# A change to a kernel

A Trainium2 kernel in raw Bass. Each change is traced through the code before it is run; then its result is given, and at the end why.

## The inputs

The reference program's inputs, by name, type and shape:

~~~text
x: float32 [16, 128, 128]
cond_64: float32 [16, 64]
mask_BxS_bf1: bool [16, 128]
L0_cond_wt: float32 [8, 128]
L0_cond_wg: float32 [8, 64]
L0_cond_w_gate: float32 [8, 128, 64]
L0_cond_w_up: float32 [8, 128, 64]
L0_cond_w_down: float32 [8, 64, 128]
L0_cond_sw_gate: float32 [128, 128]
L0_cond_sw_up: float32 [128, 128]
L0_cond_sw_down: float32 [128, 128]
L1_cond_g_norm: float32 [128]
L1_cond_Wq: float32 [128, 1024]
L1_cond_Wkv: float32 [128, 128]
L1_cond_q_scale: float32 [64]
L1_cond_k_scale: float32 [64]
L1_cond_null_attn_bias: float32 [16]
L1_cond_w0: float32 [1, 128]
L1_cond_b0: float32 [128]
L1_cond_g0: float32 [128]
L1_cond_w1: float32 [128, 128]
L1_cond_b1: float32 [128]
L1_cond_g1: float32 [128]
L1_cond_w2: float32 [128, 16]
L1_cond_b2: float32 [16]
L1_cond_Wout: float32 [1024, 128]
L1_cond_g_out: float32 [128]
~~~

## The kernel

This version passes the check below. Parts that the changes do not touch are left out, as marked.

~~~python
from contextlib import ExitStack
import numpy as np
import concourse.bass as bass
from concourse import mybir
F32 = mybir.dt.float32
BF16 = mybir.dt.bfloat16
F16 = mybir.dt.float16
U8 = mybir.dt.uint8
ALU = mybir.AluOpType
ACT = mybir.ActivationFunctionType
AX = mybir.AxisListType
B, T, H = 16, 128, 128
E, M = 8, 64
NH, D = 16, 64
EC = E * M // 128
MC = EC + 1
GB = 4
NG = B // GB
GT = GB * T
HG = 4
HGS = NH // HG
PAIRS = NH // 2
LN_EPS = 1e-5
NEG = -1e30
NORM_MIN = 1e-12
NORM_SCALE = 256.0
SLOPE = 0.01
REL = 2 * T - 1
C_IDENT, C_RANK, C_POS = 0, 128, 128 + B * E
C_FLIP, C_NSEL = C_POS + 1, C_POS + 129
CONST = C_NSEL + PAIRS * NH
C_FIRST, C_LAST = slice(0, C_FLIP), slice(C_FLIP, CONST)
ROWS = 6 * H + 2 * NH + 3 * D
def head_view(ap, g):
    v = ap.rearrange("p (G i r) -> p G r i", G=NH // 8, r=2)
    return v[:, g // 2, g % 2, :]
def build(nc, a, out):
    ctx = ExitStack()
    with ctx:
        def sb(name, shape, dt=F32):
            return ctx.enter_context(nc.sbuf_tensor(name, shape, dt))
        def psum(name, shape, dt=F32):
            return ctx.enter_context(nc.psum_tensor(name, shape, dt))
        def sem(name):
            return ctx.enter_context(nc.semaphore(name))
        const = sb("const", [128, CONST])
        ident, flip = const[:, C_IDENT:C_IDENT + 128], const[:, C_FLIP:C_FLIP + 128]
# ... lines 48 to 53 left out
        ones = sb("ones", [128, 128])
        zrow = sb("zrow", [1, GT], BF16)
        wg = sb("wg", [128, MC, 128])
        wu = sb("wu", [128, MC, 128])
        wd = sb("wd", [128, MC, 128])
        wq = sb("wq", [128, NH * D])
        wkvn = sb("wkvn", [128, NH + 2 * D])
# ... lines 61 to 64 left out
        b2, nullb = (rows[:, 6 * H + k * NH:6 * H + (k + 1) * NH] for k in range(2))
# ... lines 66 to 71 left out
        gnorm = sb("gnorm", [128, 1])
# ... lines 73 to 78 left out
        frs = sb("frs", [128, D])
        nulls = sb("nulls", [128, 8])
        w1 = sb("w1", [128, H])
        w2 = sb("w2", [128, NH])
        ph = sb("ph", [128, 4, H])
        phT = sb("phT", [128, H])
        pstat = sb("pstat", [128, 16])
        rel = sb("rel", [128, NH])
        relT = sb("relT", [NH, REL])
# ... lines 88 to 93 left out
        xT = sb("xT", [128, B * T])
# ... lines 95 to 103 left out
        cT = sb("cT", [3 * E, B * T], BF16)
# ... lines 105 to 111 left out
        fro = sb("fro", [128, 8])
# ... lines 113 to 131 left out
        on = sb("on", [128, NH, D])
# ... lines 133 to 139 left out
        osc = sb("osc", [128, H])
        ores = sb("ores", [128, H])
        bk = [psum(f"bk{i}", [128, 512]) for i in range(6)]
        bq = psum("bq", [128, 2, 512])
        scratch = nc.dram_tensor("relbias_scratch", (NH, REL), F32, kind="Internal").ap()
        l_pos, l_route, l_moe, l_att, l_mask = (sem(n) for n in (
            "l_pos", "l_route", "l_moe", "l_att", "l_mask"))
        l_rows, l_late = sem("l_rows"), sem("l_late")
        l_x = [sem(f"l_x{g}") for g in range(NG)]
        d_rel, d_bias, d_out = sem("d_rel"), sem("d_bias"), sem("d_out")
        one = {n: sem(n) for n in (
            "p_wt", "p_gl", "p_xT", "p_lg", "p_cT", "p_h1T", "p_h1", "p_h2T", "p_rel", "p_relT", "p_nvw", "p_bias", "p_xnT",
            "a_e1", "a_e2", "a_r1", "a_exp", "a_ln", "a_var", "a_nk", "a_bias", "a_xT", "a_cT", "a_xnT", "a_wo", "g_nvblk", "g_nk", "v_fror", "v_nkrow",
            "v_wt", "v_gl", "v_gld", "v_xT", "v_d", "v_cp", "v_cT", "v_hs", "v_hg", "v_hT", "v_relT", "v_var", "v_xn",
            "v_xnT", "v_nk", "v_nv", "v_nvw", "v_wkvn", "v_lnp", "v_ones", "v_fro", "v_wo", "p_fro", "a_fro", "g_mask")}
        v_set, a_set = sem("v_set"), sem("a_set")
        m_gate, m_up, m_cb, m_d, m_lk, m_hu, m_h, m_x1, m_st, m_sq, m_vr, m_sd, m_nt, m_xn = (sem(n) for n in (
            "m_gate", "m_up", "m_cb", "m_d", "m_lk", "m_hu", "m_h", "m_x1", "m_st", "m_sq", "m_vr", "m_sd", "m_nt",
            "m_xn"))
        m_gs = sem("m_gs")
        t_s, t_pT, t_av, t_q, t_kv, t_qT, t_kT, t_oT, t_anT, t_out = (sem(n) for n in (
            "t_s", "t_pT", "t_av", "t_q", "t_kv", "t_qT", "t_kT", "t_oT", "t_anT", "t_out"))
        c_exp, c_pT, c_q2, c_kv, c_kk, c_kT, c_qT, c_oT, c_anT, c_lnq, c_lno, c_out = (sem(n) for n in (
            "c_exp", "c_pT", "c_q2", "c_kv", "c_kk", "c_kT", "c_qT", "c_oT", "c_anT", "c_lnq", "c_lno", "c_out"))
        e_s, e_mx, e_nm, e_pl, e_dn, e_on, e_sq, e_ss, e_nq, e_qh, e_nl, e_st, e_var, e_no, e_mr = (
# ... lines 165 to 169 left out
        def settle(engine):
            engine.sem_inc(settled, 1)
        def live(m):
            return not isinstance(m, int) or 0 <= m < B
        def later(m):
            return not isinstance(m, int) or m > 0
        @block.sync
        def _(sp):
            def load(dst, src, s):
                sp.dma_start(dst, src).then_inc(s, 16)
            load(const[:, C_FIRST], a["c_const"][:, C_FIRST], l_route)
            load(router[:], a["p_router"], l_route)
            load(cond[:], a["cond_64"], l_route)
            for g in range(NG):
                load(xa[:, g * GB:(g + 1) * GB, :], a["x"][g * GB:(g + 1) * GB].rearrange("b t h -> t b h"), l_x[g])
                if g == 1:
                    early = slice(0, 3 * H)
                    load(rows[:, early], a["p_rows"][:, early].to_broadcast([128, 3 * H]), l_rows)
            load(w1[:], a["L1_cond_w1"], l_pos)
            late = slice(3 * H, ROWS)
            load(rows[:, late], a["p_rows"][:, late].to_broadcast([128, ROWS - 3 * H]), l_pos)
            for dst, ex, sh in ((wg, "L0_cond_w_gate", "L0_cond_sw_gate"), (wu, "L0_cond_w_up", "L0_cond_sw_up")):
                load(dst[:, 0:EC, :].rearrange("p c (e m) -> p (c e) m", m=M), a[ex].rearrange("e h m -> h e m"), l_moe)
                load(dst[:, EC, :], a[sh], l_moe)
            load(eself[:], a["c_esel"], l_moe)
            load(w2[:], a["L1_cond_w2"], l_late)
            load(const[:, C_LAST], a["c_const"][:, C_LAST], l_late)
            load(wd[:, 0:EC, :], a["L0_cond_w_down"].rearrange("(c e) m h -> (e m) c h", e=2), l_moe)
            load(wd[:, EC, :], a["L0_cond_sw_down"], l_moe)
            load(wq[:], a["L1_cond_Wq"], l_att)
            load(wkvn[:, NH:], a["L1_cond_Wkv"], l_att)
            load(wo[:], a["L1_cond_Wout"].rearrange("(c p) n -> p c n", p=128), l_att)
            load(gnorm[:], a["L1_cond_g_norm"].rearrange("(n o) -> n o", o=1), l_att)
            for half in range(2):
                hs = slice(half * D, (half + 1) * D)
                load(qsc[hs], a["L1_cond_q_scale"].rearrange("(n o) -> n o", o=1), l_att)
                load(ksc[hs], a["L1_cond_k_scale"].rearrange("(n o) -> n o", o=1), l_att)
                load(nvcol[hs], a["cond_64"][1:2, :].rearrange("o n -> n o"), l_att)
            load(masku[:], a["mask"].rearrange("(o b) t -> o b t", o=1).to_broadcast([128, B, T]), l_mask)
            sp.wait_ge(one["v_relT"], 2)
            sp.dma_start(scratch, relT[:]).then_inc(d_rel, 16)
            sp.wait_ge(d_rel, 16)
            for g in range(HGS):
                first = (8 * (g // 2) + g % 2) * REL
                src = bass.AP(tensor=scratch.tensor, offset=first, ap=[[1, 128], [2 * REL, HG], [1, T]])
                sp.dma_start(biasr[:, g * HG:(g + 1) * HG, :], src).then_inc(d_bias, 16)
            def store(m):
                sp.wait_ge(g_o, 2 * m + 2)
                sp.dma_start(out[bass.ds(m, 1)].rearrange("o t h -> (o t) h"), ores[:]).then_inc(d_out, 16)
            with sp.Fori(0, B) as m:
                store(m)
            sp.wait_ge(d_out, 16 * B)
        L_ROUTE, L_POS, L_LATE, L_MOE, L_ATT = 16 * 3, 16 * 2, 16 * 2, 16 * 7, 16 * 10
        GATE, UP = (bk[1], bk[2], bk[1], bk[2], bk[0]), (bk[3], bk[4], bk[3], bk[4], bq[:, 1, :])
        CB, Y = bk[5], bq[:, 0, :]
        @block.tensor
        def _(pe):
            mm, tr = nc.tensor.matmul, nc.tensor.transpose
            pe.wait_ge(l_route, L_ROUTE)
            tr(bk[0][:, 0:E], router[:, 0:H], ident[0:E, 0:E])
            tr(bk[0][0:D, E:2 * E], router[:, H:], ident[0:E, 0:E])
            tr(bk[0][0:D, 2 * E:2 * E + B], cond[:], ident[0:B, 0:B]).then_inc(one["p_wt"], 1)
            def logits(g):
                pe.wait_ge(one["a_xT"], g + 1)
                for b in range(g * GB, (g + 1) * GB):
                    last = mm(bk[5][:, b * E:(b + 1) * E], xT[:, b * T:(b + 1) * T], wtT[:], start=False,
                              stop=(b == B - 1), skip_group_check=True)
                if g == NG - 1:
                    last.then_inc(one["p_lg"], 1)
            pe.wait_ge(one["v_wt"], 3)
            mm(bk[0][0:B, 64:64 + E], condT[:], wgT[:], start=True, stop=True).then_inc(one["p_gl"], 1)
            for g in range(NG):
                pe.wait_ge(l_x[g], 16)
# ... lines 243 to 250 left out
                else:
                    if g == 3:
                        pe.wait_ge(one["v_hT"], 1)
                        pe.wait_ge(l_pos, L_POS)
                        mm(bk[0][:, 0:H], phT[:], w1[:], start=True, stop=True).then_inc(one["p_h1"], 1)
                    logits(g - 1)
                if g == 2:
                    pe.wait_ge(one["v_hs"], 1)
                    tr(bk[0][:, 0:H], ph[:, 0, :], ident).then_inc(one["p_h1T"], 1)
            logits(NG - 1)
            def gate_up(q, c):
                x_q = xT[:, bass.ds(q * GT, GT)]
                first = isinstance(q, int) and q == 0
                if c in (2, 3):
                    read = MC * q + c - 1
                elif not first:
                    read = MC * q if c == EC else MC * q - 2 + c
                if c in (2, 3) or not first:
                    pe.wait_ge(m_lk, read)
                mm(GATE[c][:], wg[:, c, :], x_q, start=True, stop=True).then_inc(m_gate, 1)
                if c in (2, 3) or not first:
                    pe.wait_ge(m_hu, read)
                mm(UP[c][:], wu[:, c, :], x_q, start=True, stop=True).then_inc(m_up, 1)
            def coefficients(q, c):
                if c > 0 or not isinstance(q, int) or q > 0:
                    pe.wait_ge(m_h, EC * q + c)
                settle(pe)
                mm(CB[:], esel[:, c, :], cT[:, bass.ds(q * GT, GT)], start=True, stop=True).then_inc(m_cb, 1)
            def down(q, c):
                if c < EC:
                    pe.wait_ge(m_h, EC * q + c + 1)
                else:
                    pe.wait_ge(m_hu, MC * q + MC)
                if c == 0:
                    if not isinstance(q, int) or q > 0:
                        pe.wait_ge(m_x1, q)
                    mm(Y, zrow[:, 0:128], zrow[:], start=True, stop=False, skip_group_check=True)
                for i in range(GB):
                    last = mm(Y[:, i * H:(i + 1) * H], hh[:, c, i * T:(i + 1) * T], wd[:, c, :],
                              start=False, stop=(c == MC - 1), skip_group_check=True)
                last.then_inc(m_d, 1)
            pe.wait_ge(l_moe, L_MOE)
            gate_up(0, 0)
            gate_up(0, 1)
            pe.wait_ge(one["v_cp"], 1)
            for b in range(B):
                dst = bq[:, b // 8, :].bitcast(BF16)
                last = tr(dst[0:3 * E, (b % 8) * T:(b % 8 + 1) * T], cp[:, b].rearrange("p s e -> p (s e)"), identb[:])
                if b % 8 == 7:
                    last.then_inc(one["p_cT"], 1)
            pe.wait_ge(one["a_cT"], 3)
            coefficients(0, 0)
            coefficients(0, 1)
            gate_up(0, 2)
            coefficients(0, 2)
            pe.wait_ge(l_late, L_LATE)
            pe.wait_ge(one["v_hs"], 2)
            tr(bk[0][:, 0:H], ph[:, 0, :], ident).then_inc(one["p_h2T"], 1)
            down(0, 0)
            gate_up(0, 3)
            pe.wait_ge(one["v_hT"], 2)
            mm(bk[0][:, 0:NH], phT[:], w2[:], start=True, stop=True).then_inc(one["p_rel"], 1)
            coefficients(0, 3)
            pe.wait_ge(one["a_fro"], 1)
            mm(bq[:, 1, 0:1], ones[:], fro[:, 1:2], start=True, stop=True).then_inc(one["p_fro"], 1)
            pe.wait_ge(one["v_relT"], 1)
            mm(bk[0][0:NH, 0:T], rel[:], flip, start=True, stop=True).then_inc(one["p_relT"], 1)
            down(0, 1)
            pe.wait_ge(one["v_relT"], 2)
            pe.wait_ge(one["v_fro"], 1)
            gate_up(0, 4)
            down(0, 2)
            with pe.Fori(1, NG) as q:
                for c in range(MC):
                    gate_up(q, c)
                    if c < EC:
                        coefficients(q, c)
                    if c >= 2:
                        down(q, c - 2)
                    else:
                        down(q - 1, c + 3)
            down(NG - 1, 3)
            down(NG - 1, 4)
            SB, PTB, OB, MB, XB = (bk[0], bk[1]), bk[2], bk[3], bk[4], bk[5]
# ... lines 335 to 348 left out
            def probs_T(m, g):
                if not live(m):
                    return
                pe.wait_ge(c_exp, 4 * m + g + 1)
                if later(m) or g >= 1:
                    pe.wait_ge(e_pl, 4 * m + g)
                for i in range(HG):
                    last = tr(PTB[:, i * T:(i + 1) * T], pr[:, g % 2, i, :], ident)
                last.then_inc(t_pT, 1)
# ... lines 358 to 371 left out
            def queries(m, half):
                if not live(m):
                    return
                if half == 0:
                    pe.wait_ge(g_xn, m + 1)
                mm(bq[:, half, :], xnb[:], wq[:, half * 512:(half + 1) * 512], start=True, stop=True).then_inc(t_q, 1)
            def keys_values(m):
                if not live(m):
                    return
                mm(MB[:, 0:NH + 2 * D], xnb[:], wkvn[:], start=True, stop=True).then_inc(t_kv, 1)
            def queries_T(m, half):
                if not live(m):
                    return
                pe.wait_ge(e_qh, 2 * m + half + 1)
                for c in range(4):
                    cc = 4 * half + c
                    last = tr(bq[:, half, c * T:(c + 1) * T], qh[:, 2 * cc:2 * cc + 2, :].rearrange("p h d -> p (h d)"),
                              ident)
                last.then_inc(t_qT, 1)
            def keys_T(m):
                if not live(m):
                    return
                pe.wait_ge(c_kk, m + 1)
                tr(MB[:, 0:T], kk[:].rearrange("p r d -> p (r d)"), ident).then_inc(t_kT, 1)
            def outputs_T(m, half):
                if not live(m):
                    return
                pe.wait_ge(e_on, 4 * m + 2 * half + 2)
                if half == 1:
                    pe.wait_ge(c_oT, 2 * m + 1)
                elif later(m):
                    pe.wait_ge(c_out, m)
                for c in range(4 * half, 4 * half + 4):
                    last = tr(XB[:, (c % 4) * T:(c % 4 + 1) * T], on[:, 2 * c:2 * c + 2, :].rearrange("p h d -> p (h d)"),
                              ident)
                last.then_inc(t_oT, 1)
            def null_weights_T(m):
                if not live(m):
                    return
                if live(m + 2):
                    pe.wait_ge(c_kv, m + 3)
                else:
                    pe.wait_ge(c_kT, B)
                tr(MB[0:NH, 256:256 + T], an[:], ident).then_inc(t_anT, 1)
            def project(m):
                if not live(m):
                    return
                pe.wait_ge(c_oT, 2 * m + 2)
                pe.wait_ge(c_anT, m + 1)
                for c in range(PAIRS):
                    mm(XB[:, 0:H], oT[:, c, :], wo[:, c, :], start=(c == 0), stop=False)
                mm(XB[:, 0:H], anT[:], nvw[:], start=False, stop=True).then_inc(t_out, 1)
# ... lines 424 to 447 left out
            def normalised_T(g, bank):
                pe.wait_ge(m_xn, g + 2)
                for i in range(GB):
                    last = tr(bank[:, i * T:(i + 1) * T], xc[:, g * GB + i, :], ident)
                last.then_inc(one["p_xnT"], 1)
            def biases(g):
                if g >= 2:
                    pe.wait_ge(one["a_bias"], g - 1)
                mm((bk[0], bk[5])[g % 2][:], flip, biasr[:, g * HG:(g + 1) * HG, :].rearrange("p i t -> p (i t)"),
                   start=True, stop=True).then_inc(one["p_bias"], 1)
            pe.wait_ge(m_lk, MC * NG)
            pe.wait_ge(m_hu, MC * NG)
            for g in range(NG - 1):
                normalised_T(g, bk[1 + g])
            pe.wait_ge(d_bias, 16 * HGS)
            biases(0)
            pe.wait_ge(m_h, EC * NG)
            biases(1)
            pe.wait_ge(m_x1, NG)
# ... lines 467 to 471 left out
            biases(3)
            pe.wait_ge(one["a_xnT"], 1)
            pe.wait_ge(one["g_nvblk"], 1)
            pe.wait_ge(one["a_wo"], 2)
            for c in range(PAIRS):
                last = mm(SB[1][0:NH, 0:H], nvblk[:, c, :], wo[:, c, :], start=(c == 0), stop=(c == PAIRS - 1))
# ... lines 478 to 480 left out
            queries_T(0, 1)
            pe.wait_ge(one["a_bias"], HGS)
            scores(0, 0)
            pe.wait_ge(one["a_xnT"], NG - 1)
            pe.wait_ge(one["v_nvw"], 1)
            scores(0, 1)
            normalised_T(NG - 1, XB)
            scores(0, 2)
            pe.wait_ge(one["a_xnT"], NG)
            step(0)
            step(1)
# ... lines 492 to 496 left out
        def _(act):
            fn = nc.scalar.activation
            nc.scalar.preload_act_table_set("natural_log_exp_and_others")
            def rsqrt_seed(dst, tmp, src, s, base):
                fn(tmp, src, ACT.Ln).then_inc(s, 1)
                act.wait_ge(s, base + 1)
                fn(dst, tmp, ACT.Exp, scale=-0.5).then_inc(s, 1)
            def x_T(g):
                act.wait_ge(one["p_xT"], g + 1)
                fn(xT[:, g * GT:(g + 1) * GT], bk[1 + g][:], ACT.Copy).then_inc(one["a_xT"], 1)
            def deviation(k):
                act.wait_ge(one["v_lnp"], k)
                rsqrt_seed(pstat[:, 11:12], pstat[:, 10:11], pstat[:, 8:9], one["a_r1"], 2 * k - 2)
            def silu(k):
                act.wait_ge(one["v_hg"], k)
                fn(ph[:, 2, :], ph[:, 1, :], ACT.Exp, scale=-1.0).then_inc(one["a_e1"], 1)
            x_T(0)
            deviation(1)
            x_T(1)
            silu(1)
            x_T(2)
            x_T(3)
            deviation(2)
            silu(2)
            act.wait_ge(one["v_d"], 1)
            fn(rt[:, 1], rt[:, 0], ACT.Exp, scale=0.5).then_inc(one["a_exp"], 1)
            act.wait_ge(l_moe, L_MOE)
            fn(esel[:], eself[:], ACT.Copy).then_inc(one["a_cT"], 1)
            def gate(q, c):
                act.wait_ge(m_gate, MC * q + c + 1)
                if not isinstance(q, int):
                    act.wait_ge(m_hu, MC * q - MC + c + 1)
                fn(gs[:, c, :], GATE[c][:], ACT.Copy, scale=SLOPE).then_inc(m_gs, 1)
            gate(0, 0)
            gate(0, 1)
            for half in range(2):
                act.wait_ge(one["p_cT"], half + 1)
                fn(cT[:, half * 1024:(half + 1) * 1024], bq[:, half, :].bitcast(BF16)[0:3 * E, :],
                   ACT.Copy).then_inc(one["a_cT"], 1)
            gate(0, 2)
            act.wait_ge(l_att, L_ATT)
            fn(frs[:], wkvn[:, NH + D:], ACT.Square, scale=gnorm[:, 0:1], accum_out=fro[:, 1:2]).then_inc(one["a_fro"], 1)
            gate(0, 3)
            act.wait_ge(one["v_fro"], 1)
            rsqrt_seed(fro[:, 4:5], fro[:, 3:4], fro[:, 2:3], one["a_fro"], 1)
            gate(0, 4)
            act.wait_ge(one["v_nk"], 1)
            rsqrt_seed(nulls[:, 2:3], nulls[:, 1:2], nulls[:, 0:1], one["a_nk"], 0)
            fn(wkvn[:, NH + D:], wkvn[:, NH + D:], ACT.Copy, scale=fro[:, 4:5]).then_inc(one["a_wo"], 1)
            act.wait_ge(one["v_fror"], 1)
            wo_all = wo[:].rearrange("p c n -> p (c n)")
            fn(wo_all, wo_all, ACT.Copy, scale=fro[:, 5:6]).then_inc(one["a_wo"], 1)
            def token_deviation(r):
                act.wait_ge(m_vr, 2 * r + 2)
                rsqrt_seed(rstd[:, 2, :], rstd[:, 1, :], rstd[:, 0, :], m_sd, 2 * r)
# ... lines 552 to 555 left out
            PTB, OB, MB, XB = bk[2], bk[3], bk[4], bk[5]
            def exps(m, g):
                if not live(m):
                    return
                act.wait_ge(e_nm, 4 * m + g + 1)
                if later(m) or g >= 2:
                    act.wait_ge(t_pT, 4 * m + g - 1)
                hs = slice(HG * g, HG * g + HG)
                fn(pn[:, hs], pnd[:, hs], ACT.Exp)
                for i in range(HG):
                    last = fn(pr[:, g % 2, i, :], ssb[:, g % 2, i, :], ACT.Exp, bias=nm[:, HG * g + i:HG * g + i + 1])
                last.then_inc(c_exp, 1)
            def probs_T(m, g):
                if not live(m):
                    return
                act.wait_ge(t_pT, 4 * m + g + 1)
                fn(pTh[:, g % 2].rearrange("p i t -> p (i t)"), PTB[:], ACT.Copy).then_inc(c_pT, 1)
            def squared_queries(m, half):
                if not live(m):
                    return
                act.wait_ge(t_q, 2 * m + half + 1)
                fn(q2[:, 8 * half:8 * half + 8].rearrange("p h d -> p (h d)"), bq[:, half, :],
                   ACT.Square).then_inc(c_q2, 1)
            def keys_values(m):
                if not live(m):
                    return
                act.wait_ge(t_kv, m + 1)
                if later(m):
                    act.wait_ge(g_v, 2 * m)
                fn(kvs[:], MB[:, 0:NH + 2 * D], ACT.Copy).then_inc(c_kv, 1)
            def outputs_T(m, half):
                if not live(m):
                    return
                act.wait_ge(t_oT, 2 * m + half + 1)
                fn(oT[:, 4 * half:4 * half + 4, :].rearrange("p c t -> p (c t)"), XB[:], ACT.Copy).then_inc(c_oT, 1)
            def null_weights_T(m):
                if not live(m):
                    return
                act.wait_ge(t_anT, m + 1)
                fn(anT[:], MB[0:NH, 256:256 + T], ACT.Copy).then_inc(c_anT, 1)
            def norm_seeds(m):
                if not live(m):
                    return
                act.wait_ge(e_ss, m + 1)
                rsqrt_seed(nw[:, 0, :], lns[:], ss[:], c_lnq, 2 * m)
            def unit_keys(m):
                if not live(m):
                    return
                act.wait_ge(e_nq, 3 * m + 3)
                fn(kk[:], kvs[:, NH:NH + D].rearrange("p (o d) -> p o d", o=1).to_broadcast([128, 2, D]),
                   ACT.Copy, scale=nw[:, 2, NH:NH + 1]).then_inc(c_kk, 1)
            def keys_T(m):
                if not live(m):
                    return
                act.wait_ge(t_kT, m + 1)
                fn(kT[:], MB[:, 0:T], ACT.Copy, scale=ksc8[:, 0:1]).then_inc(c_kT, 1)
            def queries_T(m, half):
                if not live(m):
                    return
                act.wait_ge(t_qT, 2 * m + half + 1)
                fn(qT[:, 4 * half:4 * half + 4, :].rearrange("p c t -> p (c t)"), bq[:, half, :],
                   ACT.Copy).then_inc(c_qT, 1)
            def output_seed(m):
                if not live(m):
                    return
                act.wait_ge(e_var, m + 1)
                rsqrt_seed(onw[:, 2:3], onw[:, 1:2], onw[:, 0:1], c_lno, 2 * m)
            def output(m):
                if not live(m):
                    return
                act.wait_ge(e_mr, m + 1)
                fn(olin[:], XB[:, 0:H], ACT.Identity, scale=onw[:, 4:5], bias=nmr[:, 0:1]).then_inc(c_out, 1)
# ... lines 628 to 650 left out
            def normalised_T(g, bank):
                act.wait_ge(one["p_xnT"], g + 1)
                fn(xT[:, g * GT:(g + 1) * GT], bank[:], ACT.Copy, scale=gnorm[:, 0:1]).then_inc(one["a_xnT"], 1)
            def biases(g):
                act.wait_ge(one["p_bias"], g + 1)
                fn(bias[:, g * HG:(g + 1) * HG, :].rearrange("p i t -> p (i t)"), (bk[0], bk[5])[g % 2][:],
                   ACT.Copy).then_inc(one["a_bias"], 1)
# ... lines 658 to 680 left out
        def _(dve):
            v = nc.vector
            done = [0]
            def link(*instrs):
                for ins in instrs:
                    ins.then_inc(v_set, 1)
                done[0] += len(instrs)
                dve.wait_ge(v_set, done[0])
            def newton(dst, y, x, t):
                link(v.tensor_tensor(t, y, y, ALU.mult))
                link(v.scalar_tensor_tensor(out=t, in0=t, scalar=-0.5, in1=x, op0=ALU.mult, op1=ALU.mult))
                link(v.scalar_tensor_tensor(out=dst, in0=t, scalar=1.5, in1=y, op0=ALU.add, op1=ALU.mult))
            v.memset(ones[:], 1.0).then_inc(one["v_ones"], 1)
            v.memset(zrow[:], 0.0)
            v.memset(vaug[:, 0, D:D + 1], 1.0)
            v.memset(vaug[:, 1, D:D + 1], 0.0)
            v.memset(relT[:, T:], NEG).then_inc(v_set, 1)
            done[0] += 1
            dve.wait_ge(one["p_wt"], 1)
# ... lines 700 to 713 left out
            def layer(k, g):
                link(v.bn_stats(pstat[:, 0:6], h))
                link(v.bn_aggr(pstat[:, 6:8], pstat[:, 0:6]))
                v.tensor_scalar(xv, pstat[:, 7:8], LN_EPS, None, ALU.add).then_inc(one["v_lnp"], 1)
                dve.wait_ge(one["a_r1"], 2 * k)
                newton(dev, y0, xv, y2)
                link(v.tensor_scalar(ph[:, 3, :], h, mean, dev, ALU.subtract, ALU.mult))
                v.tensor_tensor(hn, ph[:, 3, :], g, ALU.mult).then_inc(one["v_hg"], 1)
                dve.wait_ge(one["a_e1"], k)
                link(v.tensor_scalar(ph[:, 3, :], he, 1.0, None, ALU.add))
                link(v.reciprocal(he, ph[:, 3, :]))
                v.tensor_tensor(h, hn, he, ALU.mult).then_inc(one["v_hs"], 1)
            layer(1, g0)
            dve.wait_ge(one["p_h1T"], 1)
            v.tensor_copy(phT[:], bk[0][:, 0:H]).then_inc(one["v_hT"], 1)
            dve.wait_ge(one["p_h1"], 1)
            dve.wait_ge(l_pos, L_POS)
            link(v.tensor_tensor(h, bk[0][:, 0:H], b1, ALU.add))
            layer(2, g1)
            def by_batch(ap):
                return ap.rearrange("p (b o) -> p b o", o=1).to_broadcast([128, B, E])
# ... lines 735 to 742 left out
            link(v.tensor_tensor(top1, top1, by_batch(rs[:, 2, :]), ALU.is_equal))
            link(v.scalar_tensor_tensor(out=d2, in0=top1, scalar=NEG, in1=lg, op0=ALU.mult, op1=ALU.add))
            link(v.tensor_reduce(rs[:, 3, :], d2, AX.X, ALU.max))
            link(v.tensor_tensor(top2, d2, by_batch(rs[:, 3, :]), ALU.is_equal))
            link(v.tensor_tensor(top2, top2, rank, ALU.mult))
            link(v.tensor_reduce(rs[:, 4, :], top2, AX.X, ALU.max))
            link(v.tensor_tensor(top2, top2, by_batch(rs[:, 4, :]), ALU.is_equal))
            link(v.tensor_tensor(both, top1, top2, ALU.add))
            dve.wait_ge(one["a_exp"], 1)
            link(v.tensor_tensor(rt[:, 6], both, ex, ALU.mult),
                 v.tensor_reduce(rs[:, 6, :], ex, AX.X, ALU.add))
            link(v.tensor_reduce(rs[:, 5, :], rt[:, 6], AX.X, ALU.add))
            link(v.scalar_tensor_tensor(out=rs[:, 7, :], in0=rs[:, 6, :], scalar=1e-20, in1=rs[:, 5, :],
                                        op0=ALU.mult, op1=ALU.add))
            link(v.reciprocal(rs[:, 0, :], rs[:, 7, :]))
            link(v.tensor_tensor(rt[:, 7], rt[:, 6], by_batch(rs[:, 0, :]), ALU.mult))
            link(v.tensor_copy(cp[:, :, 0, :], rt[:, 7]))
            link(v.tensor_tensor(rt[:, 0], rt[:, 7], cp[:, :, 0, :], ALU.subtract))
            link(v.tensor_copy(cp[:, :, 1, :], rt[:, 0]))
            v.tensor_tensor(cp[:, :, 2, :], rt[:, 0], cp[:, :, 1, :], ALU.subtract).then_inc(one["v_cp"], 1)
            def later_group(q):
                return not isinstance(q, int) or q > 0
            def leaky(q, c):
                dve.wait_ge(m_gs, MC * q + c + 1)
                v.tensor_tensor(gs[:, c, :], gs[:, c, :], GATE[c][:], ALU.max).then_inc(m_lk, 1)
            def weighted(q, c):
                dve.wait_ge(m_hu, MC * q + c + 1)
                dve.wait_ge(m_cb, EC * q + c + 1)
                if later_group(q):
                    dve.wait_ge(m_d, MC * q - MC + c + 1)
                v.tensor_tensor(hh[:, c, :], hub[:, c % 2, :], CB[:], ALU.mult).then_inc(m_h, 1)
            def gated(q, c):
                dve.wait_ge(m_up, MC * q + c + 1)
                dve.wait_ge(m_lk, MC * q + c + 1)
                if c == EC and later_group(q):
                    dve.wait_ge(m_d, MC * q)
                dst = hub[:, c % 2, :] if c < EC else hh[:, c, :]
                v.tensor_tensor(dst, gs[:, c, :], UP[c][:], ALU.mult).then_inc(m_hu, 1)
            def groups_tokens(r):
                return xa[:, bass.ds(r * GB, GB), :], xc[:, bass.ds(r * GB, GB), :]
            def residual(r):
                x_r, _ = groups_tokens(r)
                dve.wait_ge(m_d, MC * r + MC)
                v.tensor_tensor(x_r, x_r, Y.rearrange("p (b h) -> p b h", b=GB), ALU.add).then_inc(m_x1, 1)
                dve.wait_ge(m_x1, r + 1)
                settle(dve)
                v.tensor_reduce(msum[:], x_r, AX.X, ALU.add).then_inc(m_st, 1)
            def centre(r):
                x_r, xc_r = groups_tokens(r)
                dve.wait_ge(m_st, 3 * r + 1)
                v.tensor_scalar(nmean[:], msum[:], 1.0 / H, None, ALU.mult).then_inc(m_st, 1)
                dve.wait_ge(m_st, 3 * r + 2)
                v.tensor_tensor(xc_r, x_r, nmean[:].rearrange("p (b o) -> p b o", o=1).to_broadcast([128, GB, H]),
                                ALU.subtract).then_inc(m_st, 1)
            def variance(r):
                dve.wait_ge(m_sq, r + 1)
                settle(dve)
                v.tensor_reduce(var[:], sq[:], AX.X, ALU.add).then_inc(m_vr, 1)
                dve.wait_ge(m_vr, 2 * r + 1)
                v.tensor_scalar(rstd[:, 0, :], var[:], 1.0 / H, LN_EPS, ALU.mult, ALU.add).then_inc(m_vr, 1)
            def deviation(r):
                dve.wait_ge(m_sd, 2 * r + 2)
                v.tensor_tensor(rstd[:, 1, :], rstd[:, 2, :], rstd[:, 2, :], ALU.mult).then_inc(m_nt, 1)
                dve.wait_ge(m_nt, 3 * r + 1)
                v.scalar_tensor_tensor(out=rstd[:, 1, :], in0=rstd[:, 1, :], scalar=-0.5, in1=rstd[:, 0, :],
                                       op0=ALU.mult, op1=ALU.mult).then_inc(m_nt, 1)
                dve.wait_ge(m_nt, 3 * r + 2)
                dve.wait_ge(m_xn, r + 1)
                v.scalar_tensor_tensor(out=rstd[:, 3, :], in0=rstd[:, 1, :], scalar=1.5, in1=rstd[:, 2, :],
                                       op0=ALU.add, op1=ALU.mult).then_inc(m_nt, 1)
            leaky(0, 0)
            gated(0, 0)
            leaky(0, 1)
            weighted(0, 0)
            gated(0, 1)
            weighted(0, 1)
            leaky(0, 2)
            gated(0, 2)
            dve.wait_ge(one["p_h2T"], 1)
            v.tensor_copy(phT[:], bk[0][:, 0:H]).then_inc(one["v_hT"], 1)
            weighted(0, 2)
            leaky(0, 3)
            dve.wait_ge(one["p_rel"], 1)
            v.tensor_tensor(rel[:], bk[0][:, 0:NH], b2, ALU.add).then_inc(one["v_relT"], 1)
            gated(0, 3)
            dve.wait_ge(one["p_fro"], 1)
            v.tensor_scalar(fro[:, 2:3], bq[:, 1, 0:1], 1e-30, H * 2.0 ** -28, ALU.max, ALU.mult).then_inc(one["v_fro"], 1)
            dve.wait_ge(one["p_relT"], 1)
            v.tensor_copy(relT[:, 0:T], bk[0][0:NH, 0:T]).then_inc(one["v_relT"], 1)
            weighted(0, 3)
            SCALE = 8.0 * NORM_SCALE * NORM_SCALE
            link(v.tensor_scalar(ksc8[:], ksc[:], qsc[:, 0:1], SCALE, ALU.mult, ALU.mult),
                 v.tensor_tensor_reduce(k2[:], nkrow, nkrow, 1.0, 0.0, ALU.mult, ALU.add, nulls[:, 3:4]))
            v.tensor_scalar(nulls[:, 0:1], nulls[:, 3:4], NORM_MIN ** 2, NORM_SCALE ** 2, ALU.max,
                            ALU.mult).then_inc(one["v_nk"], 1)
            leaky(0, 4)
            gated(0, 4)
            dve.wait_ge(one["a_fro"], 3)
            v.reciprocal(fro[:, 5:6], fro[:, 4:5]).then_inc(one["v_fror"], 1)
            dve.wait_ge(one["a_nk"], 2)
            link(v.tensor_tensor(qrow, qrow, krow, ALU.mult))
            newton(nulls[:, 4:5], nulls[:, 2:3], nulls[:, 0:1], nulls[:, 5:6])
            link(v.scalar_tensor_tensor(out=krow, in0=nkrow, scalar=nulls[:, 4:5], in1=qrow,
                                        op0=ALU.mult, op1=ALU.mult))
            v.tensor_scalar(nkrow, krow, SCALE, None, ALU.mult).then_inc(one["v_nkrow"], 1)
            with dve.Fori(1, NG) as q:
                for c in range(MC):
# ... lines 850 to 861 left out
            SB, PTB, OB, XB = (bk[0], bk[1]), bk[2], bk[3], bk[5]
# ... lines 863 to 875 left out
            def maxima(m, g):
                if not live(m):
                    return
                hs = slice(HG * g, HG * g + HG)
                dve.wait_ge(e_s, 4 * m + g + 1)
                if g == 0:
                    dve.wait_ge(e_nl, 2 * m + 2)
                v.scalar_tensor_tensor(out=nm[:, hs], in0=mx[:, hs], scalar=-1.0, in1=nnl[:, 0, hs],
                                       op0=ALU.mult, op1=ALU.min).then_inc(e_mx, 1)
            def null_shifts(m, g):
                if not live(m):
                    return
                hs = slice(HG * g, HG * g + HG)
                dve.wait_ge(e_mx, 4 * m + g + 1)
                v.tensor_tensor(pnd[:, hs], nm[:, hs], nnl[:, 0, hs], ALU.subtract).then_inc(e_nm, 1)
            def low_part(m, g):
                if not live(m):
                    return
                dve.wait_ge(c_pT, 4 * m + g + 1)
                v.tensor_tensor(pTl[:, g % 2].rearrange("p i t -> p (i t)"), PTB[:],
                                pTh[:, g % 2].rearrange("p i t -> p (i t)"), ALU.subtract).then_inc(e_pl, 1)
            o_g = OB[:, 0:HG * (D + 1)].rearrange("p (i d) -> p i d", d=D + 1)
            def sums(m, g):
                if not live(m):
                    return
                dve.wait_ge(t_av, 4 * m + g + 1)
                v.tensor_tensor(den[:, 0, :], o_g[:, :, D], pn[:, HG * g:HG * g + HG], ALU.add).then_inc(e_dn, 1)
            def inverse_sums(m, g):
                if not live(m):
                    return
                dve.wait_ge(e_dn, 8 * m + 2 * g + 1)
                v.reciprocal(den[:, 1, :], den[:, 0, :]).then_inc(e_dn, 1)
            def attention(m, g):
                if not live(m):
                    return
                dve.wait_ge(e_dn, 8 * m + 2 * g + 2)
                v.tensor_tensor(head_view(an[:], g), pn[:, HG * g:HG * g + HG], den[:, 1, :], ALU.mult)
                on_g = on[:].rearrange("p (G i r) d -> p G r i d", G=2, r=2)[:, g // 2, g % 2]
                v.tensor_tensor(on_g, o_g[:, :, 0:D],
                                den[:, 1, :].rearrange("p (i o) -> p i o", o=1).to_broadcast([128, HG, D]),
                                ALU.mult).then_inc(e_on, 1)
            def query_norms(m, half):
                if not live(m):
                    return
                dve.wait_ge(c_q2, 2 * m + half + 1)
                v.tensor_reduce(ss[:, 8 * half:8 * half + 8], q2[:, 8 * half:8 * half + 8], AX.X,
                                ALU.add).then_inc(e_sq, 1)
            def key_norm(m):
                if not live(m):
                    return
                dve.wait_ge(c_kv, m + 1)
                v.tensor_tensor_reduce(k2[:], kvs[:, NH:NH + D], kvs[:, NH:NH + D], 1.0, 0.0, ALU.mult, ALU.add,
                                       ss[:, NH:NH + 1]).then_inc(e_sq, 1)
            def scaled_norms(m):
                if not live(m):
                    return
                dve.wait_ge(e_sq, 3 * m + 3)
                v.tensor_scalar(ss[:], ss[:], NORM_MIN ** 2, NORM_SCALE ** 2, ALU.max, ALU.mult).then_inc(e_ss, 1)
# ... lines 934 to 947 left out
            def unit_queries(m, half):
                if not live(m):
                    return
                if half == 0:
                    dve.wait_ge(e_nq, 3 * m + 3)
                hs = slice(8 * half, 8 * half + 8)
                v.tensor_tensor(qh[:, hs], bq[:, half, :].rearrange("p (h d) -> p h d", d=D),
                                nw[:, 2, hs].rearrange("p (h o) -> p h o", o=1).to_broadcast([128, 8, D]),
                                ALU.mult).then_inc(e_qh, 1)
            def null_logits(m):
                if not live(m):
                    return
                v.scalar_tensor_tensor(out=nnl[:, 1, :], in0=kvs[:, 0:NH], scalar=-1.0, in1=nw[:, 2, 0:NH],
                                       op0=ALU.mult, op1=ALU.mult).then_inc(e_nl, 1)
            def biased_null_logits(m):
                if not live(m):
                    return
                dve.wait_ge(e_nl, 2 * m + 1)
                order = "p (G i r) -> p G r i"
                for G in range(2):
                    last = v.tensor_tensor(nnl[:, 0, :].rearrange("p (G r i) -> p G r i", G=2, r=2)[:, G],
                                           nnl[:, 1, :].rearrange(order, G=2, r=2)[:, G],
                                           nullb.rearrange(order, G=2, r=2)[:, G], ALU.subtract)
                last.then_inc(e_nl, 1)
            def output_sums(m):
                if not live(m):
                    return
                dve.wait_ge(t_out, m + 1)
                v.bn_stats(ost[:], XB[:, 0:H]).then_inc(e_st, 1)
            def output_variance(m):
                if not live(m):
                    return
                dve.wait_ge(e_st, 2 * m + 1)
                settle(dve)
                v.bn_aggr(omv[:], ost[:]).then_inc(e_st, 1)
# ... lines 983 to 1076 left out
            def squares(r):
                pool.wait_ge(m_st, 3 * r + 3)
                xc_r = xc[:, bass.ds(r * GB, GB), :]
                settle(pool)
                g_.tensor_tensor(sq[:], xc_r, xc_r, ALU.mult).then_inc(m_sq, 1)
# ... lines 1082 to 1088 left out
            def tokens(m):
                if not live(m):
                    return
                if later(m):
                    pool.wait_ge(t_kv, m)
                settle(pool)
                g_.tensor_copy(xnb[:], xT[:, bass.ds(m * T, T)]).then_inc(g_xn, 1)
            def masked_bias(m, g):
                if not live(m):
                    return
                if later(m):
                    pool.wait_ge(e_s, 4 * m - 3 + g)
                hs = slice(HG * g, HG * g + HG)
                settle(pool)
                g_.tensor_tensor(biasm[:, hs, :], bias[:, hs, :], maskb[:, bass.ds(m, 1), :].to_broadcast([128, HG, T]),
                                 ALU.add).then_inc(g_bias, 1)
            def batch_values(m):
                if not live(m):
                    return
                pool.wait_ge(c_kv, m + 1)
                if later(m):
                    pool.wait_ge(t_av, 4 * m)
                settle(pool)
                g_.tensor_copy(vaug[:, 0, 0:D], kvs[:, NH + D:NH + 2 * D]).then_inc(g_v, 1)
                pool.wait_ge(g_v, 2 * m + 1)
                g_.tensor_tensor(vaug[:, 1, 0:D], kvs[:, NH + D:NH + 2 * D], vaug[:, 0, 0:D],
                                 ALU.subtract).then_inc(g_v, 1)
# ... lines 1116 to 1143 left out
            def step(n):
                p, x = n - 1, n + 1
                tokens(x)
                masked_bias(n, 3)
                batch_values(n)
                masked_bias(x, 0)
                masked_bias(x, 1)
                masked_bias(x, 2)
                output(p)
# ... lines 1153 to 1167 left out
_INS = ["x", "cond_64", "mask_BxS_bf1", "L0_cond_w_gate", "L0_cond_w_up", "L0_cond_w_down", "L0_cond_sw_gate",
        "L0_cond_sw_up", "L0_cond_sw_down", "L1_cond_g_norm", "L1_cond_Wq", "L1_cond_Wkv", "L1_cond_q_scale",
        "L1_cond_k_scale", "L1_cond_w1", "L1_cond_w2", "L1_cond_Wout"]
def shape_constants():
# ... lines 1172 to 1179 left out
    rank = np.tile(np.arange(E, 0, -1, dtype=np.float32), (128, B))
# ... lines 1181 to 1185 left out
def packed(inputs):
    names = ("L1_cond_w0", "L1_cond_b0", "L1_cond_g0", "L1_cond_b1", "L1_cond_g1", "L1_cond_g_out", "L1_cond_b2",
             "L1_cond_null_attn_bias")
    vectors = [inputs[n].reshape(-1) for n in names]
    vectors += [inputs["cond_64"][0], inputs["L1_cond_q_scale"], inputs["L1_cond_k_scale"]]
    return {
        "p_rows": np.concatenate(vectors).reshape(1, ROWS),
        "p_router": np.concatenate([inputs["L0_cond_wt"], inputs["L0_cond_wg"]], axis=1),
    }
def kernel(**inputs):
# ... lines 1196 to 1202 left out
    for name, v in named:
# ... lines 1204 to 1206 left out
        aps[name] = nc.dram_tensor(f"in_{name}", v.shape, _mybir.dt.from_np(v.dtype), kind="ExternalInput").ap()
    aps["mask"] = aps["mask_BxS_bf1"]
    out = nc.dram_tensor("out_0", (B, T, H), F32, kind="ExternalOutput").ap()
# ... lines 1210 to 1213 left out
~~~

## The check

Each version is built for the chip and then run in the instruction-level simulator with its race detector on. The run must end, and the outputs must be finite and agree with the reference within bounds. A version can fail by a data race, a semaphore race, a deadlock, NaN or inf, wrong values, a read of memory that it has not written, or a refusal by the build. The simulator fills memory that was never written with NaN and refuses most reads of bytes that still belong to an earlier tile.

## Change 1, to the kernel above

~~~diff
--- before.py
+++ after.py
@@ -149,7 +149,7 @@
         d_rel, d_bias, d_out = sem("d_rel"), sem("d_bias"), sem("d_out")
         one = {n: sem(n) for n in (
             "p_wt", "p_gl", "p_xT", "p_lg", "p_cT", "p_h1T", "p_h1", "p_h2T", "p_rel", "p_relT", "p_nvw", "p_bias", "p_xnT",
-            "a_e1", "a_e2", "a_r1", "a_exp", "a_ln", "a_var", "a_nk", "a_bias", "a_xT", "a_cT", "a_xnT", "a_wo", "g_nvblk", "g_nk", "v_fror", "v_nkrow",
+            "a_e1", "a_e2", "a_r1", "a_exp", "a_ln", "a_var", "a_nk", "a_bias", "a_xT", "a_cT", "a_xnT", "a_hT", "a_relT", "a_wo", "g_nvblk", "g_nk", "v_fror", "v_nkrow",
             "v_wt", "v_gl", "v_gld", "v_xT", "v_d", "v_cp", "v_cT", "v_hs", "v_hg", "v_hT", "v_relT", "v_var", "v_xn",
             "v_xnT", "v_nk", "v_nv", "v_nvw", "v_wkvn", "v_lnp", "v_ones", "v_fro", "v_wo", "p_fro", "a_fro", "g_mask")}
         v_set, a_set = sem("v_set"), sem("a_set")
@@ -206,7 +206,7 @@
                 load(ksc[hs], a["L1_cond_k_scale"].rearrange("(n o) -> n o", o=1), l_att)
                 load(nvcol[hs], a["cond_64"][1:2, :].rearrange("o n -> n o"), l_att)
             load(masku[:], a["mask"].rearrange("(o b) t -> o b t", o=1).to_broadcast([128, B, T]), l_mask)
-            sp.wait_ge(one["v_relT"], 2)
+            sp.wait_ge(one["a_relT"], 1)
             sp.dma_start(scratch, relT[:]).then_inc(d_rel, 16)
             sp.wait_ge(d_rel, 16)
             for g in range(HGS):
@@ -222,6 +222,8 @@
         L_ROUTE, L_POS, L_LATE, L_MOE, L_ATT = 16 * 3, 16 * 2, 16 * 2, 16 * 7, 16 * 10
         GATE, UP = (bk[1], bk[2], bk[1], bk[2], bk[0]), (bk[3], bk[4], bk[3], bk[4], bq[:, 1, :])
         CB, Y = bk[5], bq[:, 0, :]
+        def filled(q, c):
+            return c + 2 if isinstance(q, int) and q == 0 and c in (2, 3) else MC * q + c + 1
         @block.tensor
         def _(pe):
             mm, tr = nc.tensor.matmul, nc.tensor.transpose
@@ -291,34 +293,36 @@
                 last.then_inc(m_d, 1)
             pe.wait_ge(l_moe, L_MOE)
             gate_up(0, 0)
+            pe.wait_ge(l_late, L_LATE)
+            pe.wait_ge(one["v_hs"], 2)
+            tr(Y[:, 0:H], ph[:, 0, :], ident).then_inc(one["p_h2T"], 1)
             gate_up(0, 1)
+            pe.wait_ge(one["a_hT"], 1)
+            mm(Y[:, 0:NH], phT[:], w2[:], start=True, stop=True).then_inc(one["p_rel"], 1)
+            x_0 = xT[:, 0:GT]
+            mm(GATE[EC][:], wg[:, EC, :], x_0, start=True, stop=True).then_inc(m_gate, 1)
+            pe.wait_ge(one["v_relT"], 1)
+            mm(Y[0:NH, 0:T], rel[:], flip, start=True, stop=True).then_inc(one["p_relT"], 1)
+            mm(UP[EC][:], wu[:, EC, :], x_0, start=True, stop=True).then_inc(m_up, 1)
             pe.wait_ge(one["v_cp"], 1)
+            pe.wait_ge(one["a_relT"], 1)
             for b in range(B):
-                dst = bq[:, b // 8, :].bitcast(BF16)
+                dst = (CB[:], Y)[b // 8].bitcast(BF16)
                 last = tr(dst[0:3 * E, (b % 8) * T:(b % 8 + 1) * T], cp[:, b].rearrange("p s e -> p (s e)"), identb[:])
                 if b % 8 == 7:
                     last.then_inc(one["p_cT"], 1)
             pe.wait_ge(one["a_cT"], 3)
             coefficients(0, 0)
+            pe.wait_ge(one["a_fro"], 1)
+            mm(Y[:, 0:1], ones[:], fro[:, 1:2], start=True, stop=True).then_inc(one["p_fro"], 1)
             coefficients(0, 1)
             gate_up(0, 2)
             coefficients(0, 2)
-            pe.wait_ge(l_late, L_LATE)
-            pe.wait_ge(one["v_hs"], 2)
-            tr(bk[0][:, 0:H], ph[:, 0, :], ident).then_inc(one["p_h2T"], 1)
+            pe.wait_ge(one["v_fro"], 1)
             down(0, 0)
             gate_up(0, 3)
-            pe.wait_ge(one["v_hT"], 2)
-            mm(bk[0][:, 0:NH], phT[:], w2[:], start=True, stop=True).then_inc(one["p_rel"], 1)
             coefficients(0, 3)
-            pe.wait_ge(one["a_fro"], 1)
-            mm(bq[:, 1, 0:1], ones[:], fro[:, 1:2], start=True, stop=True).then_inc(one["p_fro"], 1)
-            pe.wait_ge(one["v_relT"], 1)
-            mm(bk[0][0:NH, 0:T], rel[:], flip, start=True, stop=True).then_inc(one["p_relT"], 1)
             down(0, 1)
-            pe.wait_ge(one["v_relT"], 2)
-            pe.wait_ge(one["v_fro"], 1)
-            gate_up(0, 4)
             down(0, 2)
             with pe.Fori(1, NG) as q:
                 for c in range(MC):
@@ -520,22 +524,26 @@
             silu(2)
             act.wait_ge(one["v_d"], 1)
             fn(rt[:, 1], rt[:, 0], ACT.Exp, scale=0.5).then_inc(one["a_exp"], 1)
+            act.wait_ge(one["p_h2T"], 1)
+            fn(phT[:], bq[:, 0, 0:H], ACT.Copy).then_inc(one["a_hT"], 1)
             act.wait_ge(l_moe, L_MOE)
             fn(esel[:], eself[:], ACT.Copy).then_inc(one["a_cT"], 1)
             def gate(q, c):
-                act.wait_ge(m_gate, MC * q + c + 1)
+                act.wait_ge(m_gate, filled(q, c))
                 if not isinstance(q, int):
                     act.wait_ge(m_hu, MC * q - MC + c + 1)
                 fn(gs[:, c, :], GATE[c][:], ACT.Copy, scale=SLOPE).then_inc(m_gs, 1)
             gate(0, 0)
             gate(0, 1)
+            act.wait_ge(one["p_relT"], 1)
+            fn(relT[:, 0:T], bq[0:NH, 0, 0:T], ACT.Copy).then_inc(one["a_relT"], 1)
+            act.wait_ge(l_att, L_ATT)
+            fn(frs[:], wkvn[:, NH + D:], ACT.Square, scale=gnorm[:, 0:1], accum_out=fro[:, 1:2]).then_inc(one["a_fro"], 1)
             for half in range(2):
                 act.wait_ge(one["p_cT"], half + 1)
-                fn(cT[:, half * 1024:(half + 1) * 1024], bq[:, half, :].bitcast(BF16)[0:3 * E, :],
+                fn(cT[:, half * 1024:(half + 1) * 1024], (bk[5][:], bq[:, 0, :])[half].bitcast(BF16)[0:3 * E, :],
                    ACT.Copy).then_inc(one["a_cT"], 1)
             gate(0, 2)
-            act.wait_ge(l_att, L_ATT)
-            fn(frs[:], wkvn[:, NH + D:], ACT.Square, scale=gnorm[:, 0:1], accum_out=fro[:, 1:2]).then_inc(one["a_fro"], 1)
             gate(0, 3)
             act.wait_ge(one["v_fro"], 1)
             rsqrt_seed(fro[:, 4:5], fro[:, 3:4], fro[:, 2:3], one["a_fro"], 1)
@@ -752,6 +760,8 @@
             link(v.tensor_tensor(rt[:, 6], both, ex, ALU.mult),
                  v.tensor_reduce(rs[:, 6, :], ex, AX.X, ALU.add))
             link(v.tensor_reduce(rs[:, 5, :], rt[:, 6], AX.X, ALU.add))
+            dve.wait_ge(one["p_rel"], 1)
+            v.tensor_tensor(rel[:], bq[:, 0, 0:NH], b2, ALU.add).then_inc(one["v_relT"], 1)
             link(v.scalar_tensor_tensor(out=rs[:, 7, :], in0=rs[:, 6, :], scalar=1e-20, in1=rs[:, 5, :],
                                         op0=ALU.mult, op1=ALU.add))
             link(v.reciprocal(rs[:, 0, :], rs[:, 7, :]))
@@ -772,7 +782,7 @@
                     dve.wait_ge(m_d, MC * q - MC + c + 1)
                 v.tensor_tensor(hh[:, c, :], hub[:, c % 2, :], CB[:], ALU.mult).then_inc(m_h, 1)
             def gated(q, c):
-                dve.wait_ge(m_up, MC * q + c + 1)
+                dve.wait_ge(m_up, filled(q, c))
                 dve.wait_ge(m_lk, MC * q + c + 1)
                 if c == EC and later_group(q):
                     dve.wait_ge(m_d, MC * q)
@@ -815,20 +825,14 @@
             leaky(0, 1)
             weighted(0, 0)
             gated(0, 1)
+            dve.wait_ge(one["p_fro"], 1)
+            v.tensor_scalar(fro[:, 2:3], bq[:, 0, 0:1], 1e-30, H * 2.0 ** -28, ALU.max, ALU.mult).then_inc(one["v_fro"], 1)
             weighted(0, 1)
             leaky(0, 2)
             gated(0, 2)
-            dve.wait_ge(one["p_h2T"], 1)
-            v.tensor_copy(phT[:], bk[0][:, 0:H]).then_inc(one["v_hT"], 1)
             weighted(0, 2)
             leaky(0, 3)
-            dve.wait_ge(one["p_rel"], 1)
-            v.tensor_tensor(rel[:], bk[0][:, 0:NH], b2, ALU.add).then_inc(one["v_relT"], 1)
             gated(0, 3)
-            dve.wait_ge(one["p_fro"], 1)
-            v.tensor_scalar(fro[:, 2:3], bq[:, 1, 0:1], 1e-30, H * 2.0 ** -28, ALU.max, ALU.mult).then_inc(one["v_fro"], 1)
-            dve.wait_ge(one["p_relT"], 1)
-            v.tensor_copy(relT[:, 0:T], bk[0][0:NH, 0:T]).then_inc(one["v_relT"], 1)
             weighted(0, 3)
             SCALE = 8.0 * NORM_SCALE * NORM_SCALE
             link(v.tensor_scalar(ksc8[:], ksc[:], qsc[:, 0:1], SCALE, ALU.mult, ALU.mult),
~~~

### Trace

1. Hunks in order.
- Semaphores `a_hT` and `a_relT` are added.
- SP's wait before the `scratch` store becomes `a_relT` 1.
- `filled(q, c)` gives the `m_gate`/`m_up` value for chunk c.
- PE moves h2T, rel, relT and fro into `Y` (bq bank 0). Chunk 4's gate (bk0) and up (bq bank 1) go third. The cT transposes use bk5 and `Y`. The old blocks and `gate_up(0, 4)` are removed.
- ACT copies `phT` and `relT`, the Frobenius square moves up, and cT is read from bk5 and bq bank 0.
- DVE adds `rel` inside the routing code.
- `gated` uses `filled`.
- DVE's fro scaling moves ahead of `weighted(0, 1)`, and its `phT`/`rel`/`relT` blocks are removed.

2. Names and resources. The printed semaphore lists hold 14 load/DMA names, 54 in `one`, 2 sets, 15 `m_`, 10 `t_`, 12 `c_`, 15 `e_` and a few more. Two more stay below the 256 on the core, of which some are reserved. No SBUF or PSUM tensor is added.

3. Operand legality. ACT reads `bq[:, 0, 0:H]` and `bq[0:NH, 0, 0:T]`, which are [128,128] and [16,128] fp32, into SBUF tensors of matching extents. bk5 bitcast to BF16 is [128,1024]. Rows 0:24 match `cT`'s 1024-column half. `CB[:]` and `bk[5][:]` are access patterns like the old `bq[:, half, :]`. DVE's `rel` add has one PSUM input, and `b2` lies in SBUF. ACT and DVE may read PSUM. Each cT transpose writes 128 bf16 columns, an even contiguous run on a word boundary. The functions used are still Copy, Square, Exp, Ln and Identity.

4. Do the reordered chunks break the counters? PE issues gates 0, 1, 4, 2, 3, so `m_gate` reaches 1..5 in that order, and `m_up` does the same. `filled(0, c)` is 1, 2, 4, 5, 5 for c = 0..4. Chunk 2 is the fourth (4), chunk 3 the fifth (5), and chunk 4 is the third and waits for 5, which covers it. ACT still issues gates 0..4 and DVE leaky 0..4, so `m_gs`, `m_lk` and `m_hu` keep their meaning. A register q takes `MC * q + c + 1`: q=1, c=0 gives 6, the first increment in the loop. For q=3, c=4 it is 20, the last. All increments of each counter come from one engine, in order.

5. Bank reuse across groups. `gate_up(0, 2)` waits `m_lk` 1 and `m_hu` 1, so bk1 and bk3 are free; `gate_up(0, 3)` waits 2 and 2. `gate_up(1, 0)` waits 3, which is chunk 2 on bk1. `gate_up(1, 4)` waits 5 on bk0 and bq bank 1, which is `leaky(0, 4)`/`gated(0, 4)`. The early chunk 4 therefore rests untouched until consumed, provided nobody else uses those banks. rel, relT and h2T left bk0, and fro and cT left bq bank 1, so none does.

6. Is bk0 free when the early gate 4 is written? Its last content is the `p_h1` product. DVE reads it in `link(v.tensor_tensor(h, bk[0][:, 0:H], b1, ...))` before `layer(2, g1)`, which ends in `v_hs` 2. PE waits `v_hs` 2 before the h2T transpose, earlier than the gate matmul. Closed.

7. `Y` in sequence, since a collision of engines on one bank and quadrant is an error by the Trainium skill's PSUM page.
- h2T: read by ACT after `p_h2T`; `a_hT` 1 is waited before the rel matmul.
- rel: read by DVE after `p_rel`; `v_relT` 1 is waited before the flip matmul.
- relT: read by ACT after `p_relT`; `a_relT` 1 is waited before the transposes.
- cT half 1: read by ACT after `p_cT` 2; `a_cT` 3 (esel, half 0, half 1) is waited before fro.
- fro: read by DVE after `p_fro`; `v_fro` 1 is waited before `down(0, 0)`.
- `down(0, 0)` starts with the zrow matmul, start=True, which covers all 512 columns, so no stale written-bit matters.
Every handover closes.

8. bk5. Logits lie there and DVE reads them in routing. Those reads precede `v_cp`, since the linked chain from `lg` ends there, and PE waits `v_cp`. ACT's read of half 0 runs beside PE's writes to `Y`, another bank. `coefficients(0, 0)` follows `a_cT` 3 and its start=True product covers all of bk5. The logits group ended with stop at b=15, and its skipped group check leaves no accumulation to protect.

9. `phT`. Could ACT overwrite it while PE reads it for `p_h1`? DVE waits `p_h1`, produces h, signals `v_hs` 2, PE waits that and signals `p_h2T`, and ACT waits that. The chain also covers DVE's older write. PE reads the new bytes after `a_hT`. `w2` and flip are under `l_late`, now waited before either use. `b2` is under `l_pos`, already waited by DVE.

10. `relT`. DVE's memset of columns 128..254 raises `v_set`, waited in the next link. It precedes `v_relT`, PE's flip, `p_relT`, ACT's copy and `a_relT`, which SP waits. All 255 columns are therefore written and ordered before the store.

11. Do removed waits uncover `l_att` data? DVE's `ksc8` uses `ksc` and `qsc` without a direct wait. ACT's `l_att` wait, then `a_fro` 1, PE's `p_fro` and DVE's `p_fro` wait still precede it, earlier than before. `ones` is DVE's first write, and PE's use comes after `v_cp`. `a_fro` counts 1 for the Square, then 2 and 3 for the seed, so base 1 remains right.

12. Deadlock walk.
- ACT passes `v_d`, raises `a_exp`, and waits `p_h2T`. PE needs only loads and `v_hs` 2 for that, both before DVE's `a_exp` wait.
- `a_hT` frees `p_rel`. DVE, stopped at `p_rel`, adds and raises `v_relT`. PE raises `p_relT`.
- ACT has done gates 0 and 1 (`m_gate` 1, 2), copies relT, squares, then waits `p_cT`. PE needs `v_cp` and `a_relT`, and neither depends on `p_cT`.
- After `a_cT` 3, `m_cb` 1 comes, then fro with `a_fro` already 1.
- DVE does leaky 0, gated 0, leaky 1, weighted 0 (`m_h` 1), gated 1, `p_fro`, `v_fro`, then weighted 1 with `m_cb` 2, which needs `m_h` 1.
- ACT's gate 2 needs `m_gate` 4, PE's needs `m_lk` 1. Chunk 3 needs `v_fro` on PE, already given.
- ACT's seed waits `v_fro`, then gate 4. DVE raises `v_nk` before `leaky(0, 4)`, and ACT waits for it only after gate 4. No cycle.

13. Left-out lines. The PE prelude lines (first groups) are hidden, so an earlier use of bq cannot be checked there. The Pool lines are hidden too, so a waiter for `v_relT` 2 or `v_hT` 2 is not visible. Printed code has none left.

14. Weighing. No fault was found. The riskiest new access is the chain of five short tenants in `Y` ahead of `down(0, 0)`. It is closed by `pe.wait_ge(one["v_fro"], 1)` and the four waits before it. The reordered chunk counters are closed by `filled`. The forecast is a pass, with the remaining doubt in the unseen prelude and Pool lines.

Verdict before the run: it passes the check (chance of passing: 90 in 100).

### Result

The version passed the check.

## Why change 1 passed

A near version failed with a semaphore race:

~~~text
SemaphoreRace: Activation (I-1073) waits for semaphore $172 m_gate >= 4, which can be met by PE (I-218) (incremented it to 4) and also by PE (I-229) (incremented it to 5): on hardware the wait may pass after either.
~~~

From that version to this one:

~~~diff
--- before.py
+++ after.py
@@ -223,4 +223,6 @@
         GATE, UP = (bk[1], bk[2], bk[1], bk[2], bk[0]), (bk[3], bk[4], bk[3], bk[4], bq[:, 1, :])
         CB, Y = bk[5], bq[:, 0, :]
+        def filled(q, c):
+            return c + 2 if isinstance(q, int) and q == 0 and c in (2, 3) else MC * q + c + 1
         @block.tensor
         def _(pe):
@@ -299,8 +301,8 @@
             mm(Y[:, 0:NH], phT[:], w2[:], start=True, stop=True).then_inc(one["p_rel"], 1)
             x_0 = xT[:, 0:GT]
-            mm(GATE[EC][:], wg[:, EC, :], x_0, start=True, stop=True)
+            mm(GATE[EC][:], wg[:, EC, :], x_0, start=True, stop=True).then_inc(m_gate, 1)
             pe.wait_ge(one["v_relT"], 1)
             mm(Y[0:NH, 0:T], rel[:], flip, start=True, stop=True).then_inc(one["p_relT"], 1)
-            mm(UP[EC][:], wu[:, EC, :], x_0, start=True, stop=True)
+            mm(UP[EC][:], wu[:, EC, :], x_0, start=True, stop=True).then_inc(m_up, 1)
             pe.wait_ge(one["v_cp"], 1)
             pe.wait_ge(one["a_relT"], 1)
@@ -322,6 +324,4 @@
             coefficients(0, 3)
             down(0, 1)
-            pe.sem_inc(m_gate, 1)
-            pe.sem_inc(m_up, 1)
             down(0, 2)
             with pe.Fori(1, NG) as q:
@@ -530,5 +530,5 @@
             fn(esel[:], eself[:], ACT.Copy).then_inc(one["a_cT"], 1)
             def gate(q, c):
-                act.wait_ge(m_gate, MC * q + c + 1)
+                act.wait_ge(m_gate, filled(q, c))
                 if not isinstance(q, int):
                     act.wait_ge(m_hu, MC * q - MC + c + 1)
@@ -783,5 +783,5 @@
                 v.tensor_tensor(hh[:, c, :], hub[:, c % 2, :], CB[:], ALU.mult).then_inc(m_h, 1)
             def gated(q, c):
-                dve.wait_ge(m_up, MC * q + c + 1)
+                dve.wait_ge(m_up, filled(q, c))
                 dve.wait_ge(m_lk, MC * q + c + 1)
                 if c == EC and later_group(q):
~~~

The likeliest break was chunk 4's move ahead of chunks 2 and 3. PE fills 0, 1, 4, 2, 3, while ACT and DVE consume 0 to 4. Two things keep this right. Each early matmul carries its own increment (`.then_inc(m_gate, 1)`, `.then_inc(m_up, 1)`). `filled` then gives waits 1, 2, 4, 5, 5, so chunk 4 waits for 5, which its third increment precedes.

The near version left those two matmuls uncounted and later issued `pe.sem_inc(m_gate, 1)` after `down(0, 1)`. Its `gate(0, 3)` waited for 4. I-218 is likely chunk 3's gate matmul and I-229 likely that bare increment. The PE waits between them ask at most `m_h` 3, from `weighted(0, 2)`, which DVE issues before `leaky(0, 3)`, so nothing shows chunk 3's product finished.

The deciding rule comes from the Trainium skill's PSUM page: a sequencer instruction waits only for earlier ones to be dispatched, while an increment attached to a matmul fires on its completion. The TensorE page adds that matmuls complete in program order. The message shows the same ambiguity: the wait "may pass after either". In the passing version every `m_gate` and `m_up` increment shown rides on a matmul. Behaviour on a chip: not run.

The trace in hindsight. The forecast was right. Step 4 decided it: it lists the fill order and the waits 1, 2, 4, 5, 5, and notes one engine raises each counter in order. It did not say why that order holds, namely that each increment is attached to a matmul; this is the very point on which the near version failed. Steps 6 to 10 close the bank, `phT` and `relT` handovers with real lines. Steps 5 and 8 lean partly on left-out lines, for other users of the banks and for the logits reads; step 13 admits the hidden prelude and Pool lines. The pass settles those doubts for the simulator only.

To carry over. When a matmul is moved ahead of others that share its counter, keep the increment on the matmul and renumber the waits to the new order; a later bare `sem_inc` on PE does not show that earlier matmuls have completed unless a PE wait or drain before it covers them.
